# A change to a kernel

A Trainium2 kernel in raw Bass. Each change is traced through the code before it is run; then its result is given, and at the end why.

## The inputs

From the reference program:

~~~python
kernel_name = 'mk_adaln_d1_jaxref_r8_1b26e7'
~~~

The reference program's inputs, by name, type and shape:

~~~text
L0_attn_x: float32 [8, 1024, 128]
L0_attn_ln1_w: float32 [6, 128]
L0_attn_ln1_b: float32 [6, 128]
L0_attn_wq: float32 [6, 128, 128]
L0_attn_wk: float32 [6, 128, 128]
L0_attn_wv: float32 [6, 128, 128]
L0_attn_wo: float32 [6, 128, 128]
L0_attn_bo: float32 [6, 128]
L0_attn_ln2_w: float32 [6, 128]
L0_attn_ln2_b: float32 [6, 128]
L0_attn_w1: float32 [6, 128, 512]
L0_attn_w2: float32 [6, 512, 128]
L0_ffn_w_gate: float32 [352, 128]
L0_ffn_w_up: float32 [352, 128]
L0_ffn_w_down: float32 [128, 352]
L0_c: float32 [8, 128]
L0_wmod: float32 [128, 768]
~~~

## The kernel

This version passes the check below. Parts that the changes do not touch are left out, as marked.

~~~python
from contextlib import ExitStack
import numpy as np
import concourse.bass as bass
from concourse import mybir
F32 = mybir.dt.float32
F16 = mybir.dt.float16
I32 = mybir.dt.int32
ALU = mybir.AluOpType
ACT = mybir.ActivationFunctionType
AX = mybir.AxisListType
P = 128
LN_EPS = 1e-5
# ... lines 13 to 20 left out
ROW_SIZE, WEIGHT_SIZE, HIDDEN_DOWN = 2.0 ** 11, 2.0 ** 12, 2.0 ** -15
BOUND_FLOOR = 2.0 ** -60
def adaln_block(nc, x, ln1_w, ln1_b, wq, wk, wv, wo, bo, ln2_w, ln2_b, w1, w2,
                w_gate, w_up, w_down, cond, wmod, out):
    B, SEQ, D = x.shape
    DEPTH = wq.shape[0]
    HEADS = 8
    DH = D // HEADS
    HID = w1.shape[2]
    HC = HID // P
    T = SEQ // P
    W = T * D
    HALF = W // 2
    TH = T // 2
    PIECES = 2 * HC
    ITEMS = DEPTH * B
    INNER = w_gate.shape[0]
    IC = -(-INNER // P)
# ... lines 39 to 48 left out
    with ctx:
# ... lines 50 to 53 left out
        def after(eng, semaphore, value):
            if not (isinstance(value, int) and value <= 0):
                eng.wait_ge(semaphore, value)
# ... lines 57 to 59 left out
        mod_out = sb("mod_out", B * 4 * D)
        halves = sb("halves", 2 * DEPTH * HID)
        w1_hi, w1_lo, w2_hi, w2_lo = (halves[:, n * DEPTH * HID // 2:(n + 1) * DEPTH * HID // 2].bitcast(F16) for n in range(4))
        KINDS = 3 * DEPTH
# ... lines 64 to 66 left out
        downs = sb("downs", KINDS)
        ups = sb("ups", KINDS)
        mlp_up = sb("mlp_up", DEPTH)
        bo_rows = sb("bo_rows", DEPTH * D)
        ln_rows = sb("ln_rows", D, 4 * DEPTH)
        ln_cols = sb("ln_cols", 4 * DEPTH)
# ... lines 73 to 83 left out
        stage = [hidden[:, n * DEPTH * HID:(n + 1) * DEPTH * HID] for n in range(2)]
        cond_b = hidden[:, 2 * DEPTH * HID:2 * DEPTH * HID + W]
# ... lines 86 to 95 left out
        wmod_s = norm2_t[:, 0:6 * D]
# ... lines 97 to 108 left out
        ring_pair = ctx.enter_context(nc.psum_tensor("ring_pair", [P, W], F32))
        ring = [ring_pair[:, n * HALF:(n + 1) * HALF] for n in range(2)]
# ... lines 111 to 114 left out
        f_gate_bank = [ring[0][:, 0:INNER], mlp[0][:, 0:INNER]]
        f_up_bank = [ring[1][:, 0:INNER], mlp[1][:, 0:INNER]]
        def tile(buf, t):
            return buf[:, t * D:(t + 1) * D]
        def half_rows(buf, h):
            return buf[:, :].rearrange("p (c k) -> p c k", k=W)[:, :, h * HALF:(h + 1) * HALF]
        def layer_col(kind, layer):
            return ln_cols[:, bass.ds(kind * DEPTH + layer, 1)]
# ... lines 123 to 133 left out
        mod_out_done, mod_out_copied, mod_out_steps = (
            sem(n) for n in ("mod_out_done", "mod_out_copied", "mod_out_steps"))
        bound_steps, bounds_ready, bounds_turned, downs_ready, downs_done, scales_ready, weights_hi_ready, weights_ready = (
            sem(n) for n in ("bound_steps", "bounds_ready", "bounds_turned", "downs_ready", "downs_done", "scales_ready",
                             "weights_hi_ready", "weights_ready"))
        bn0_done, mean0_steps, ve0_ready, pow0_done, rstd0_ready, centred0 = (
            sem(n) for n in ("bn0_done", "mean0_steps", "ve0_ready", "pow0_done", "rstd0_ready", "centred0"))
        front_hat_ready, front_scaled, front_ready = (sem(n) for n in ("front_hat_ready", "front_scaled", "front_ready"))
# ... lines 142 to 182 left out
        def _(sp):
            sp.dma_start(cond_s[:, 0:D], cond).then_inc(cond_loaded, 16)
            sp.dma_start(wmod_s, wmod).then_inc(wmod_loaded, 16)
            for n, rows in enumerate((ln1_w, ln1_b, ln2_w, ln2_b)):
                sp.dma_start(ln_rows[n * DEPTH:(n + 1) * DEPTH, :], rows).then_inc(ln_loaded, 16)
            for b in range(2):
                sp.dma_start(x_in[:, b * W:(b + 1) * W], x_rows[b]).then_inc(x_loaded[b], 16)
            sp.dma_start(stage[0].rearrange("p (l k) -> p l k", l=DEPTH), w1.rearrange("l f h -> f l h")).then_inc(stage_loaded, 16)
            for l in range(DEPTH):
                sp.dma_start(stage[1][:, l * HID:(l + 1) * HID].rearrange("p (c o) -> p c o", c=HC),
                             w2[l].rearrange("(c p) o -> p c o", p=P)).then_inc(stage_loaded, 16)
            bo_src = bo.rearrange("l o -> (l o)").rearrange("(a k) -> a k", a=1)
            sp.dma_start(bo_rows[:, :], bo_src.to_broadcast((P, DEPTH * D))).then_inc(bo_loaded, 16)
# ... lines 196 to 213 left out
            with sp.Fori(1, DEPTH) as l:
# ... lines 215 to 220 left out
            for n, wt in enumerate((w_gate, w_up)):
# ... lines 222 to 248 left out
            for v in range(first, LAG + 1):
                emit(v, range(0, v + 1))
            with engine.Fori(LAG + 1, UNITS) as v:
                emit(v, range(0, LAG + 1))
            for v in range(UNITS, UNITS + LAG):
                emit(v, range(v - UNITS + 1, LAG + 1))
        @block.tensor
        def _(pe):
            pe.wait_ge(identity_ready, 1)
            pe.wait_ge(cond_silu, 1)
            nc.tensor.transpose(mlp[0][:, 0:B], cond_s[:, 4 * D:5 * D], identity[0:B, 0:B]).then_inc(cond_turned, 1)
            pe.wait_ge(ln_loaded, 4 * 16)
            nc.tensor.transpose(mlp[1][:, 0:4 * DEPTH], ln_rows[:, :],
                                identity[0:4 * DEPTH, 0:4 * DEPTH]).then_inc(ln_turned, 1)
            pe.wait_ge(cond_ready, 1)
            pe.wait_ge(wmod_loaded, 16)
            for b in range(B):
                o = pair[b * 2 * D // W]
                c = b * 2 * D % W
                last = nc.tensor.matmul(o[:, c:c + 2 * D], tile(cond_b, b), wmod_s[:, 0:2 * D], start=True, stop=True)
# ... lines 269 to 282 stand in the diff
            def turn_norm1(i):
                pe.wait_ge(norm1_ready, i + 1)
                after(pe, q_prob_t_ready, i)
                for t in range(T):
                    last = nc.tensor.transpose(tile(S0, t), tile(norm1, t), identity[:, :])
                last.then_inc(t1_done, 1)
            def product_k(i):
                pe.wait_ge(norm1_t_ready, i + 1)
                pe.wait_ge(wk_ready, 16 * (i // B + 1))
                after(pe, x_mid_ready, i)
                for h in range(2):
                    last = nc.tensor.matmul(S1[:, h * HALF:(h + 1) * HALF], wk_s[:, :],
                                            norm1_t[:, h * HALF:(h + 1) * HALF], start=True, stop=True)
                last.then_inc(k_done, 1)
            def product_q(i):
                pe.wait_ge(norm1_t_ready, i + 1)
                pe.wait_ge(wq_ready, 16 * (i // B + 1))
                for t in range(T):
                    last = nc.tensor.matmul(tile(S0, t), tile(norm1_t, t), wq_s[:, :], start=True, stop=True)
                last.then_inc(q_done, 1)
# ... lines 303 to 324 left out
                pe.wait_ge(q_prob_ready, i + 1)
                for t in range(T):
                    last = nc.tensor.transpose(tile(S0, t), tile(q_prob, t), identity[:, :])
                last.then_inc(q_turned, 1)
            def attend(i):
                pe.wait_ge(ctx_o_ready, i + 1)
                pe.wait_ge(q_prob_t_ready, i + 1)
                for t in range(T):
                    last = nc.tensor.matmul(tile(S1, t), tile(q_prob_t, t), ctx_o, start=True, stop=True)
                last.then_inc(attn_done, 1)
            def turn_norm2(i):
                pe.wait_ge(norm2_ready, i + 1)
                if isinstance(i, int) and i == 0:
                    pe.wait_ge(mod_out_copied, B)
                else:
                    pe.wait_ge(hidden_copied, PIECES * i)
                for t in range(T):
                    last = nc.tensor.transpose(tile(ring_pair, t), tile(norm2, t), identity[:, :])
                last.then_inc(t2_done, 1)
            def first_mlp(i, n):
# ... lines 345 to 357 stand in the diff
                h = t // TH
                o = mlp[h][:, (t % TH) * D:(t % TH + 1) * D]
                if t % TH == 0:
                    pe.wait_ge(weights_ready, 2 * DEPTH)
                    pe.wait_ge(hidden_lo_ready, 2 * i + h + 1)
                    after(pe, x_ready, 2 * (i - 1) + h + 1)
                for c in range(HC):
                    hi, lo = (w[:, bass.ds((i // B) * HID + c * D, D)] for w in (w2_hi, w2_lo))
                    rows_hi, rows_lo = (a[:, c * W + t * D:c * W + (t + 1) * D] for a in (hidden_hi, hidden_lo))
                    nc.tensor.matmul(o, rows_hi, hi, start=(c == 0), stop=False)
                    nc.tensor.matmul(o, rows_hi, lo, start=False, stop=False)
                    last = nc.tensor.matmul(o, rows_lo, hi, start=False, stop=(c == HC - 1))
                if t % TH == TH - 1:
                    last.then_inc(mlp_done, 1)
            def emit(v, stages):
                ahead, attention, norm, first, second, late = (n in stages for n in range(LAG + 1))
                a, n, f, s = v - 1, v - 2, v - 3, v - 4
                if second: second_mlp(s, 0)
                if attention: product_q(a)
                if second: second_mlp(s, 1)
                if first: first_mlp(f, 0)
                if attention: turn_k(a)
                if first: first_mlp(f, 1)
# ... lines 381 to 386 stand in the diff
                if first: first_mlp(f, 4)
                if second: second_mlp(s, 4)
                if first: first_mlp(f, 5)
                if attention: context(a)
                if attention: turn_q(a)
                if first: first_mlp(f, 6)
                if attention: context_out(a)
                if first: first_mlp(f, 7)
                if attention: attend(a)
                if second: second_mlp(s, 5)
                if ahead: turn_norm1(v)
                if norm: turn_norm2(n)
# ... lines 399 to 408 stand in the diff
            pe.wait_ge(f_w_steps, W_STEPS)
            for n in range(2):
                for c in range(IC):
                    rows = P if c < IC - 1 else REST
                    last = nc.tensor.transpose(S0[:, n * HALF + c * P:n * HALF + c * P + rows],
                                               f_w_q[0:rows, (n * IC + c) * D:(n * IC + c + 1) * D], identity[0:rows, 0:rows])
                last.then_inc(f_w_turned, 1)
            for c in range(IC):
                rows = P if c < IC - 1 else REST
                last = nc.tensor.transpose(S1[0:rows, c * D:(c + 1) * D],
                                           f_w_q[:, 2 * IC * D + c * P:2 * IC * D + c * P + rows], identity[:, :])
            last.then_inc(f_w_turned, 1)
            drain(emit, 3)
            pe.wait_ge(x_ready, 2 * ITEMS)
            pe.wait_ge(f_w_ready, 4)
            fwt_gate, fwt_up, fwt_down = f_wt[:, 0:INNER], f_wt[:, INNER:2 * INNER], f_wt[:, 2 * INNER:]
            def products(u, t):
                rows_t = f_x_q_t[:, t * P:(t + 1) * P]
                after(pe, f_act_ready, TH * u + t - 1)
                nc.tensor.matmul(f_gate_bank[t % 2], rows_t, fwt_gate, start=True, stop=True).then_inc(f_gate_done, 1)
# ... lines 429 to 451 left out
                if 2 in stages:
                    u = v - 2
                    for t in range(1, TH):
                        products(u, t)
                if 5 in stages:
                    u = v - 5
                    pe.wait_ge(f_hid_q_t_ready, TH * (u + 1))
                    after(pe, f_scaled, u)
                    for t in range(TH):
                        for c in range(IC):
                            rows = P if c < IC - 1 else REST
                            last = nc.tensor.matmul(f_down_bank[:, t * D:(t + 1) * D],
                                                    f_hid_q_t[0:rows, c * HALF + t * P:c * HALF + (t + 1) * P],
                                                    fwt_down[0:rows, c * D:(c + 1) * D], start=(c == 0), stop=(c == IC - 1))
                    last.then_inc(f_down_done, 1)
            ffn_phases(emit_ffn, pe, 2)
        @block.scalar
        def _(act):
            act.wait_ge(cond_loaded, 16)
            act.activation(cond_s[:, D:2 * D], cond_s[:, 0:D], ACT.Exp, scale=-1.0).then_inc(cond_exp, 1)
# ... lines 472 to 477 stand in the diff
                after(act, q_done, i)
                act.activation(norm1_t, S0[:, :], ACT.Identity, scale=layer_col(LN1W, i // B),
                               bias=layer_col(LN1B, i // B)).then_inc(norm1_t_ready, 1)
            def exp_k(i):
                act.wait_ge(k_max_ready, i + 1)
                after(act, k_turned, i)
                after(act, k_rec_ready, i)
                act.activation(k_exp_t, S1[:, :], ACT.Exp, bias=k_neg_max, accum_out=k_sum).then_inc(k_exp_t_ready, 1)
            def copy_k(i):
                act.wait_ge(k_turned, i + 1)
                after(act, z_done, i)
                act.activation(k_exp, S1[:, :], ACT.Copy).then_inc(k_exp_ready, 1)
            def exp_q(i):
                act.wait_ge(q_shifted, i + 1)
                after(act, q_prob_ready, i)
                act.activation(q_exp, q_shift, ACT.Exp).then_inc(q_exp_ready, 1)
            def copy_q(i):
                act.wait_ge(q_turned, i + 1)
                after(act, attn_done, i)
                act.activation(q_prob_t, S0[:, :], ACT.Copy).then_inc(q_prob_t_ready, 1)
            def normalise2(i, h):
                for t in range(h * TH, (h + 1) * TH):
# ... lines 500 to 503 left out
                    last = act.activation(tile(norm2, t), x_all[:, bass.ds((i % B) * W + t * D, D)], ACT.Identity,
                                          scale=rstd2[:, t:t + 1], bias=nmr2[:, t:t + 1])
                if h == 1:
                    last.then_inc(norm2_ready, 1)
            def second_norm_t(i):
                act.wait_ge(t2_done, i + 1)
                if isinstance(i, int) and i == 0:
                    act.wait_ge(scales_ready, 1)
                after(act, hidden_done, PIECES * i)
                act.activation(norm2_hi, ring_pair[:, :], ACT.Identity, scale=layer_col(LN2W, i // B),
                               bias=layer_col(LN2B, i // B)).then_inc(norm2_hi_ready, 1)
                act.wait_ge(scales_ready, 1)
                after(act, norm2_lo_ready, i)
                act.activation(norm2_t, ring_pair[:, :], ACT.Identity, scale=layer_col(LN2W, i // B),
                               bias=layer_col(LN2B, i // B)).then_inc(norm2_t_ready, 1)
            def copy_hidden(i, n):
                h, c = n // HC, n % HC
                act.wait_ge(hidden_done, PIECES * i + n + 1)
                if c == 0:
                    after(act, hidden_lo_ready, 2 * (i - 1) + h + 1)
                act.activation(hidden_t[:, c * W + h * HALF:c * W + (h + 1) * HALF], ring[n % 2], ACT.Copy,
                               scale=HIDDEN_DOWN).then_inc(hidden_copied, 1)
            def hidden_high(i, h):
                act.wait_ge(leaky_done, 2 * i + h + 1)
                after(act, mlp_done, 2 * (i - 1) + h + 1)
                act.activation(half_rows(hidden_hi, h), half_rows(hidden_t, h), ACT.Copy).then_inc(hidden_hi_ready, 1)
            def front_hat(b):
                for t in range(T):
                    if t == 0:
                        act.wait_ge(ln_ready, 1)
                        act.wait_ge(rstd0_ready, b + 1)
# ... lines 535 to 551 stand in the diff
                if first: copy_hidden(f, 0)
                if attention: copy_k(a)
                if attention: exp_q(a)
                if first: copy_hidden(f, 1)
                if norm: normalise2(n, 0)
                if first: copy_hidden(f, 2)
                if first: copy_hidden(f, 3)
                if norm: normalise2(n, 1)
                if first: copy_hidden(f, 4)
                if first: copy_hidden(f, 5)
                if attention: copy_q(a)
# ... lines 563 to 578 stand in the diff
            def gate_up(u, t):
                act.wait_ge(f_gate_done, TH * u + t + 1)
                if t == 0:
                    after(act, f_hid_ready, u)
                act.activation(f_act[:, t * INNER:(t + 1) * INNER], f_gate_bank[t % 2], ACT.Silu).then_inc(f_act_ready, 1)
                act.wait_ge(f_up_done, TH * u + t + 1)
                act.activation(f_up[:, t * INNER:(t + 1) * INNER], f_up_bank[t % 2], ACT.Copy).then_inc(f_up_ready, 1)
            def emit_ffn(v, stages):
                if 2 in stages:
                    u = v - 2
                    act.wait_ge(f_x_turned, u + 1)
                    after(act, f_up_done, TH * u)
                    act.activation(f_x_q_t, f_x_bank, ACT.Copy).then_inc(f_x_q_t_ready, 1)
                    gate_up(u, 0)
                if 5 in stages:
                    u = v - 5
                    for t in range(TH):
                        act.wait_ge(f_hid_turned, TH * u + t + 1)
                        if t == 0:
                            after(act, f_down_done, u)
                        to = f_hid_q_t.rearrange("p (c k) -> p c k", c=IC)[:, :, t * P:(t + 1) * P]
                        bank = f_turn_bank[t % 2].rearrange("p (c k) -> p c k", k=P)
                        act.activation(to[:, 0:IC - 1, :], bank[:, 0:IC - 1, :], ACT.Copy)
                        act.activation(to[0:REST, IC - 1, :], bank[0:REST, IC - 1, :], ACT.Copy).then_inc(f_hid_q_t_ready, 1)
                if 2 in stages:
                    gate_up(v - 2, 1)
                if 1 in stages:
                    act.wait_ge(f_x_exponent, v)
                    act.activation(f_x_m, f_x_m, ACT.Relu, scale=ROUND_MAGIC, bias=minus_magic[:, :]).then_inc(f_x_magic, 1)
# ... lines 608 to 610 left out
                if 3 in stages:
                    act.wait_ge(f_hid_exponent, v - 2)
                    act.activation(f_hid_m, f_hid_m, ACT.Relu, scale=ROUND_MAGIC, bias=minus_magic[:, :]).then_inc(f_hid_magic, 1)
                if 0 in stages:
                    for t in range(TH):
                        if t == 0:
                            act.wait_ge(scales_ready, 1)
                            act.wait_ge(f_rstd_ready, v + 1)
                            after(act, f_h_scaled, v)
                        last = act.activation(f_x_hat[:, t * D:(t + 1) * D], x_all[:, bass.ds(v * HALF + t * D, D)], ACT.Identity,
                                              scale=rstd0[:, t:t + 1], bias=nmr0[:, t:t + 1])
# ... lines 622 to 625 left out
            for n in range(2):
                act.wait_ge(f_w_turned, n + 1)
                act.activation(f_wt[:, n * INNER:(n + 1) * INNER], S0[:, n * HALF:n * HALF + INNER], ACT.Copy).then_inc(f_w_ready, 1)
            act.wait_ge(f_w_turned, 3)
            act.activation(f_wt[:, 2 * INNER:2 * INNER + (IC - 1) * D], S1[:, 0:(IC - 1) * D], ACT.Copy).then_inc(f_w_ready, 1)
            act.activation(f_wt[0:REST, 2 * INNER + (IC - 1) * D:2 * INNER + IC * D],
                           S1[0:REST, (IC - 1) * D:IC * D], ACT.Copy).then_inc(f_w_ready, 1)
            ffn_phases(emit_ffn, act, 2)
        @block.vector
        def _(dve):
# ... lines 636 to 642 left out
            nc.vector.tensor_copy(cond_b.rearrange("p (b k) -> p b k", b=B),
                                  mlp[0][:, 0:B].unsqueeze(2).to_broadcast((P, B, P))).then_inc(cond_ready, 1)
            dve.wait_ge(ln_turned, 1)
            nc.vector.tensor_copy(ln_cols[:, :], mlp[1][:, 0:4 * DEPTH]).then_inc(ln_ready, 1)
            def held(value):
                return value if isinstance(value, int) else dve.snap(value)
# ... lines 649 to 652 left out
            def sums(bn, tiles, bn_done, steps, n):
# ... lines 654 to 657 left out
                nc.vector.tensor_tensor(gap, part[:, 1], part[:, 4], ALU.subtract).then_inc(steps, 1)
# ... lines 659 to 669 left out
            def front_stats(b):
                dve.wait_ge(ln_ready, 1)
                if b < 2:
                    dve.wait_ge(x_loaded[b], 16)
                else:
                    dve.wait_ge(x_rest_loaded, 16 * (b - 1))
                after(dve, rstd0_ready, b)
                bn_rows(lambda t: x_in[:, bass.ds((b % 2) * W + t * D, D)], bn0, T, bn0_done)
                sums(bn0, T, bn0_done, mean0_steps, b)
                means(mean0, T, mean0_steps, b, sign=-1)
                variances(ve0, T, mean0_steps, ve0_ready, b)
            def front_apply(b):
                for t in range(T):
                    last = nc.vector.scalar_tensor_tensor(
                        out=x_all[:, bass.ds(b * W + t * D, D)], in0=x_in[:, bass.ds(b * W + t * D, D)],
                        scalar=mean0[:, t:t + 1], in1=mod_in[:, bass.ds(b * 2 * D + D, D)],
                        op0=ALU.add, op1=ALU.mult)
                last.then_inc(centred0, 1)
                dve.wait_ge(centred0, b + 1)
                dve.wait_ge(rstd0_ready, b + 1)
                for t in range(T):
                    last = nc.vector.scalar_tensor_tensor(
                        out=x_all[:, bass.ds(b * W + t * D, D)], in0=x_all[:, bass.ds(b * W + t * D, D)],
                        scalar=rstd0[:, t:t + 1], in1=mod_in[:, bass.ds(b * 2 * D, D)], op0=ALU.mult, op1=ALU.add)
                last.then_inc(front_ready, 1)
            def bn1_rows(i):
                dve.wait_ge(ln_ready, 1)
                if isinstance(i, int) and i < B:
# ... lines 698 to 701 left out
            def normalise1(i):
                dve.wait_ge(rstd1_ready, i + 1)
                after(dve, z_done, i)
                for t in range(T):
                    last = nc.vector.tensor_scalar(tile(norm1, t), x_all[:, bass.ds((i % B) * W + t * D, D)],
                                                   mean1[:, t:t + 1], rstd1[:, t:t + 1], ALU.subtract, ALU.mult)
# ... lines 708 to 717 left out
            def shift_q(i):
                dve.wait_ge(q_max_ready, i + 1)
                after(dve, q_exp_ready, i)
                nc.vector.tensor_tensor(heads(q_shift), heads(S0[:, :]), q_max[:, :].unsqueeze(2).to_broadcast((P, GROUPS, DH)),
                                        ALU.subtract).then_inc(q_shifted, 1)
# ... lines 723 to 769 left out
            def prepare_gates():
                dve.wait_ge(mod_out_copied, B)
                mo = mod_out[:, :].rearrange("p (b k) -> p b k", b=B)
                nc.vector.tensor_scalar(mo[:, :, 2 * D:3 * D], mo[:, :, 2 * D:3 * D], 1.0, None, ALU.add).then_inc(mod_out_steps, 1)
                for n, g in enumerate((mo[:, :, 0:D], mo[:, :, 3 * D:4 * D])):
# ... lines 775 to 784 left out
            def prepare_bounds():
                sizes = ups[:, 0:2 * DEPTH]
                norm = ln_cols[:, LN2W * DEPTH:(LN2B + 1) * DEPTH]
                nc.vector.tensor_scalar(sizes, norm, -1.0, None, ALU.mult).then_inc(bound_steps, 1)
                dve.wait_ge(stage_loaded, 16 * (DEPTH + 1))
                for n in range(2):
                    nc.vector.tensor_reduce(bounds[:, (n + 1) * DEPTH:(n + 2) * DEPTH], stage[n].rearrange("p (l k) -> p l k", l=DEPTH),
                                            AX.X, ALU.max, apply_absolute_value=True).then_inc(bound_steps, 1)
                dve.wait_ge(bound_steps, 1)
                nc.vector.tensor_tensor(sizes, sizes, norm, ALU.max).then_inc(bound_steps, 1)
                dve.wait_ge(bound_steps, 4)
                nc.vector.scalar_tensor_tensor(out=bounds[:, 0:DEPTH], in0=sizes[:, 0:DEPTH], scalar=1.01 * D ** 0.5,
                                               in1=sizes[:, DEPTH:2 * DEPTH], op0=ALU.mult, op1=ALU.add).then_inc(bounds_ready, 1)
            def power_of_two(ap):
                return nc.vector.tensor_scalar(ap.bitcast(I32), ap.bitcast(I32), EXPONENT_BITS, None, ALU.bitwise_and)
            def prepare_downs():
                dve.wait_ge(bounds_turned, 1)
                nc.vector.tensor_reduce(row_bounds[:, :], mlp[0][0:KINDS, 0:P], AX.X, ALU.max).then_inc(bound_steps, 1)
                dve.wait_ge(bound_steps, 5)
                nc.vector.tensor_scalar(row_bounds[:, :], row_bounds[:, :], BOUND_FLOOR, None, ALU.max).then_inc(bound_steps, 1)
                dve.wait_ge(bound_steps, 6)
                nc.vector.tensor_copy(down_rows[:, 0:P], row_bounds[:, :].to_broadcast((KINDS, P))).then_inc(bound_steps, 1)
                dve.wait_ge(bound_steps, 7)
                nc.vector.reciprocal(down_rows[:, P:2 * P], down_rows[:, 0:P]).then_inc(bound_steps, 1)
                dve.wait_ge(bound_steps, 8)
                power_of_two(down_rows[:, P:2 * P]).then_inc(downs_ready, 1)
            def prepare_scales():
                dve.wait_ge(downs_done, 1)
                nc.vector.tensor_copy(downs[:, :], mlp[1][:, 0:KINDS]).then_inc(bound_steps, 1)
                dve.wait_ge(bound_steps, 9)
                nc.vector.reciprocal(ups[:, :], downs[:, :]).then_inc(bound_steps, 1)
                dve.wait_ge(bound_steps, 10)
                nc.vector.tensor_scalar(ups[:, :], ups[:, :], 1.5, None, ALU.mult).then_inc(bound_steps, 1)
                dve.wait_ge(bound_steps, 11)
                power_of_two(ups[:, :]).then_inc(bound_steps, 1)
                for kind in (LN2W, LN2B):
                    col = ln_cols[:, kind * DEPTH:(kind + 1) * DEPTH]
                    nc.vector.scalar_tensor_tensor(out=col, in0=col, scalar=ROW_SIZE, in1=downs[:, 0:DEPTH],
                                                   op0=ALU.mult, op1=ALU.mult).then_inc(bound_steps, 1)
                nc.vector.tensor_scalar(downs[:, DEPTH:KINDS], downs[:, DEPTH:KINDS], WEIGHT_SIZE, None, ALU.mult).then_inc(bound_steps, 1)
                dve.wait_ge(bound_steps, 12)
                nc.vector.scalar_tensor_tensor(out=mlp_up[:, :], in0=ups[:, 0:DEPTH], scalar=1.0 / (ROW_SIZE * WEIGHT_SIZE * HIDDEN_DOWN),
                                               in1=ups[:, DEPTH:2 * DEPTH], op0=ALU.mult, op1=ALU.mult).then_inc(bound_steps, 1)
# ... lines 828 to 842 stand in the diff
                if norm:
# ... lines 844 to 849 stand in the diff
                if ahead: bn1_rows(v)
                if attention: sum_q(a)
                if ahead: sums(bn1, T, bn1_done, mean1_steps, v)
                if attention: inverse_q(a)
                if attention: scale_z(a)
                if ahead: means(mean1, T, mean1_steps, v)
                if attention: affine_z(a)
                if ahead:
                    after(dve, rstd1_ready, v)
                    variances(ve1, T, mean1_steps, ve1_ready, v)
                if first: leaky(f, 0)
# ... lines 861 to 870 stand in the diff
                    sums(bn2, T, bn2_done, mean2_steps, a)
                if ahead: max_k(v)
                if attention:
# ... lines 874 to 885 stand in the diff
            nc.vector.tensor_scalar(ca, ca, 1.0, None, ALU.add).then_inc(mod_in_ready, 1)
            dve.wait_ge(mod_in_ready, 1)
            front_apply(0)
            phases(emit, dve)
            drain(emit, 0)
            def blocks(ap):
                return ap.rearrange("p (g k) -> p g k", k=FP4_BLOCK)
            def spread(ap, n):
                return ap.unsqueeze(2).to_broadcast((P, n, FP4_BLOCK))
            def block_max(src, top):
                return nc.vector.tensor_reduce(top[:, :], blocks(src), AX.X, ALU.max, apply_absolute_value=True)
            def block_scale(top, scale):
                return nc.vector.tensor_scalar(scale[:, :], top[:, :], 1.0 / FP4_MAX, FP4_TINY, ALU.mult, ALU.max)
            def block_inverse(scale, inv):
                return nc.vector.reciprocal(inv[:, :], scale[:, :])
            def block_ties(inv):
                return nc.vector.tensor_scalar(inv[:, :], inv[:, :], -TIES_DOWN, None, ALU.mult)
            def exponent(magic, value):
                return nc.vector.tensor_scalar(magic.bitcast(I32), value.bitcast(I32), EXPONENT_BITS, None, ALU.bitwise_and)
            def lift(value, magic):
                return nc.vector.scalar_tensor_tensor(out=value, in0=magic, scalar=ROUND_MAGIC, in1=value, op0=ALU.add, op1=ALU.add)
            def lower(rounded, value, magic):
                return nc.vector.scalar_tensor_tensor(out=rounded, in0=magic, scalar=ROUND_MAGIC, in1=value, op0=ALU.add,
                                                      op1=ALU.subtract)
# ... lines 910 to 928 left out
            nc.vector.tensor_tensor(f_w_n, f_w_m, f_w_n, ALU.subtract).then_inc(f_w_steps, 1)
            dve.wait_ge(f_w_steps, 9)
            nc.vector.tensor_tensor(blocks(f_w_q), blocks(f_w_n), spread(f_w_scale[:, :], n_w), ALU.mult).then_inc(f_w_steps, 1)
            def emit_ffn(v, stages):
# ... lines 933 to 970 left out
                if 5 in stages:
# ... lines 972 to 974 left out
                    nc.vector.tensor_tensor(f_out.rearrange("p (t d) -> p t d", d=D), f_down_bank.rearrange("p (t d) -> p t d", d=D),
                                            mod_out[:, bass.ds((u // 2) * 4 * D + 3 * D, D)].unsqueeze(1).to_broadcast((P, TH, D)),
# ... lines 977 to 985 left out
                if 0 in stages:
                    dve.wait_ge(f_h_scaled, v + 1)
                    f_h_rows = f_h.rearrange("p (t d) -> p t d", d=D)
                    nc.vector.tensor_tensor(f_h_rows, f_h_rows,
                                            mod_out[:, bass.ds((v // 2) * 4 * D + D, D)].unsqueeze(1).to_broadcast((P, TH, D)),
# ... lines 991 to 1031 left out
        def _(pool):
            pool.memset(identity[:, :], 0.0).then_inc(const_steps, 1)
            pool.memset(head_mask[:, :], 1.0).then_inc(const_steps, 1)
            pool.memset(minus_half[:, :], -0.5).then_inc(const_steps, 1)
            pool.memset(minus_magic[:, :], -ROUND_MAGIC).then_inc(const_steps, 1)
            pool.wait_ge(const_steps, 4)
            pool.affine_select(out=identity[:, :], in_=identity[:, :], compare_op=ALU.not_equal, fill=1.0, base=0,
                               pattern=[[-1, P]], channel_multiplier=1).then_inc(identity_ready, 1)
            m = head_mask[:, :].rearrange("p (h d) -> p h d", d=DH)
            pool.affine_select(out=m, in_=m, compare_op=ALU.is_ge, fill=0.0, base=0,
                               pattern=[[-DH, HEADS], [0, DH]], channel_multiplier=1).then_inc(const_steps, 1)
            pool.wait_ge(const_steps, 5)
            pool.affine_select(out=m, in_=m, compare_op=ALU.is_ge, fill=0.0, base=DH - 1,
                               pattern=[[DH, HEADS], [0, DH]], channel_multiplier=-1).then_inc(mask_ready, 1)
            def root(rstd, ve, tiles, ve_count, rstd_ready):
                return pool.tensor_tensor(rstd[:, 0:tiles], ve[:, 0:tiles], minus_half[:, 0:tiles], ALU.pow).then_inc(rstd_ready, 1)
            def front_root(b):
                pool.wait_ge(ve0_ready, b + 1)
                after(pool, front_ready, b)
                root(rstd0, ve0, T, b + 1, pow0_done)
                pool.wait_ge(pow0_done, b + 1)
                pool.tensor_tensor(nmr0[:, :], mean0[:, :], rstd0[:, :], ALU.mult).then_inc(rstd0_ready, 1)
            def front_rows(b):
# ... lines 1055 to 1064 stand in the diff
                after(pool, norm1_ready, j)
                root(rstd1, ve1, T, j + 1, rstd1_ready)
            def root2(i):
                pool.wait_ge(ve2_ready, i + 1)
                after(pool, norm2_ready, i)
                root(rstd2, ve2, T, i + 1, pow2_done)
                pool.wait_ge(pow2_done, i + 1)
                pool.tensor_tensor(nmr2[:, :], mean2[:, :], rstd2[:, :], ALU.mult).then_inc(rstd2_ready, 1)
            def norm2_low(i):
                pool.wait_ge(norm2_t_ready, i + 1)
                after(pool, hidden_done, PIECES * i)
                pool.tensor_tensor(norm2_lo, norm2_t, norm2_hi, ALU.subtract).then_inc(norm2_lo_ready, 1)
            def hidden_low(i, h):
                pool.wait_ge(hidden_hi_ready, 2 * i + h + 1)
                after(pool, mlp_done, 2 * (i - 1) + h + 1)
                pool.tensor_tensor(half_rows(hidden_lo, h), half_rows(hidden_t, h), half_rows(hidden_hi, h),
                                   ALU.subtract).then_inc(hidden_lo_ready, 1)
            def normalise_q(i):
                pool.wait_ge(q_rec_ready, i + 1)
                after(pool, q_turned, i)
                pool.tensor_tensor(q_prob.rearrange("p (g d) -> p g d", d=DH), q_exp.rearrange("p (g d) -> p g d", d=DH),
                                   q_rec[:, :].unsqueeze(2).to_broadcast((P, GROUPS, DH)), ALU.mult).then_inc(q_prob_ready, 1)
            def emit(v, stages):
                ahead, attention, norm, first, second, late = (n in stages for n in range(LAG + 1))
                if first: norm2_low(v - 3)
                if norm: root2(v - 2)
# ... lines 1091 to 1100 stand in the diff
            pool.wait_ge(hidden_lo_ready, 2 * (ITEMS - 3) + 1)
            pool.wait_ge(attn_done, ITEMS)
            for n in range(2):
                c = (n * IC + IC - 1) * D
                pool.memset(f_w[REST:P, c:c + D], 0.0).then_inc(f_w_padded, 1)
            def blocks(ap):
                return ap.rearrange("p (g k) -> p g k", k=FP4_BLOCK)
            def spread(ap, n):
                return ap.unsqueeze(2).to_broadcast((P, n, FP4_BLOCK))
            def tiles(ap):
                return ap.rearrange("p (t d) -> p t d", d=D)
            def rows(u, n):
                return mod_out[:, bass.ds((u // 2) * 4 * D + n * D, D)].unsqueeze(1).to_broadcast((P, TH, D))
            def gate(u):
                pool.wait_ge(x_ready, 2 * (ITEMS - B) + u + 1)
                xu = x_all[:, bass.ds(u * HALF, HALF)]
                pool.tensor_tensor(tiles(f_g), tiles(xu), rows(u, 0), ALU.mult).then_inc(f_gated, 1)
                pool.wait_ge(x_back_loaded, 16 * (u // 2 + 1))
                pool.wait_ge(f_gated, u + 1)
                pool.tensor_tensor(xu, f_g, x_in[:, bass.ds((u % 4) * HALF, HALF)], ALU.add).then_inc(f_x1_ready, 1)
# ... lines 1121 to 1178 left out
~~~

## The check

Each version is built for the chip and then run in the instruction-level simulator with its race detector on. The run must end, and the outputs must be finite and agree with the reference within bounds. A version can fail by a data race, a semaphore race, a deadlock, NaN or inf, wrong values, a read of memory that it has not written, or a refusal by the build. The simulator fills memory that was never written with NaN and refuses most reads of bytes that still belong to an earlier tile.

## Change 1, to the kernel above

~~~diff
--- before.py
+++ after.py
@@ -269,14 +269,14 @@
                 if b % (B // 2) == B // 2 - 1:
                     last.then_inc(mod_in_done, 1)
             pe.wait_ge(mod_in_copied, 2)
-            def prepare_mod_out():
-                for b in range(B):
-                    after(pe, mod_out_copied, b - 1)
-                    nc.tensor.matmul(ring[b % 2], tile(cond_b, b), wmod_s[:, 2 * D:6 * D],
-                                     start=True, stop=True).then_inc(mod_out_done, 1)
-            def prepare_scales():
+            for b in range(B):
+                after(pe, mod_out_copied, b - 1)
+                nc.tensor.matmul(ring[b % 2], tile(cond_b, b), wmod_s[:, 2 * D:6 * D],
+                                 start=True, stop=True).then_inc(mod_out_done, 1)
+            def prepare_bounds():
                 pe.wait_ge(bounds_ready, 1)
                 nc.tensor.transpose(mlp[0][0:KINDS, 0:P], bounds[:, :], identity[:, :]).then_inc(bounds_turned, 1)
+            def prepare_downs():
                 pe.wait_ge(downs_ready, 1)
                 nc.tensor.matmul(mlp[1][:, 0:KINDS], down_rows[:, P:2 * P], identity[0:KINDS, 0:KINDS],
                                  start=True, stop=True).then_inc(downs_done, 1)
@@ -345,13 +345,13 @@
                 h, c = n // HC, n % HC
                 hi, lo = (w[:, bass.ds((i // B) * HID + c * P, P)] for w in (w1_hi, w1_lo))
                 rows_hi, rows_lo = (a[:, h * HALF:(h + 1) * HALF] for a in (norm2_hi, norm2_lo))
-                pe.wait_ge(weights_ready, 2 * DEPTH)
+                pe.wait_ge(weights_ready, DEPTH)
                 if n == 0:
                     pe.wait_ge(norm2_t_ready, i + 1)
                 after(pe, hidden_copied, PIECES * i + n - 1)
                 nc.tensor.matmul(ring[n % 2], hi, rows_hi, start=True, stop=False)
                 nc.tensor.matmul(ring[n % 2], lo, rows_hi, start=False, stop=False)
-                pe.wait_ge(weights_ready, 2 * DEPTH)
+                pe.wait_ge(weights_ready, DEPTH)
                 pe.wait_ge(norm2_lo_ready, i + 1)
                 nc.tensor.matmul(ring[n % 2], hi, rows_lo, start=False, stop=True).then_inc(hidden_done, 1)
             def second_mlp(i, t):
@@ -381,6 +381,8 @@
                 if second: second_mlp(s, 2)
                 if first: first_mlp(f, 2)
                 if attention: product_z(a)
+                if isinstance(v, int) and v == 1:
+                    prepare_bounds()
                 if first: first_mlp(f, 3)
                 if second: second_mlp(s, 3)
                 if attention: turn_z(a)
@@ -399,10 +401,8 @@
                 if second: second_mlp(s, 6)
                 if ahead: product_k(v)
                 if second: second_mlp(s, 7)
-                if isinstance(v, int) and v == 0:
-                    prepare_mod_out()
                 if isinstance(v, int) and v == 1:
-                    prepare_scales()
+                    prepare_downs()
             phases(emit, pe)
             for n in range(3):
                 drain(emit, n)
@@ -472,6 +472,9 @@
             for n in range(2):
                 act.wait_ge(mod_in_done, n + 1)
                 act.activation(mod_in[:, n * W:(n + 1) * W], pair[n][:, :], ACT.Copy).then_inc(mod_in_copied, 1)
+            for b in range(B):
+                act.wait_ge(mod_out_done, b + 1)
+                act.activation(mod_out[:, b * 4 * D:(b + 1) * 4 * D], ring[b % 2], ACT.Copy).then_inc(mod_out_copied, 1)
             act.wait_ge(ln_ready, 1)
             def first_norm_t(i):
                 act.wait_ge(t1_done, i + 1)
@@ -535,17 +538,12 @@
                     last = act.activation(x_all[:, bass.ds(b * W + t * D, D)], x_in[:, bass.ds((b % 2) * W + t * D, D)], ACT.Identity,
                                           scale=rstd0[:, t:t + 1], bias=nmr0[:, t:t + 1])
                 last.then_inc(front_hat_ready, 1)
-            def prepare_mod_out():
-                for b in range(B):
-                    act.wait_ge(mod_out_done, b + 1)
-                    act.activation(mod_out[:, b * 4 * D:(b + 1) * 4 * D], ring[b % 2], ACT.Copy).then_inc(mod_out_copied, 1)
-            def prepare_weights():
+            def prepare_weights(n):
                 act.wait_ge(scales_ready, 1)
-                for n, to in enumerate((w1_hi, w2_hi)):
-                    for l in range(DEPTH):
-                        c = (n + 1) * DEPTH + l
-                        act.activation(to[:, l * HID:(l + 1) * HID], stage[n][:, l * HID:(l + 1) * HID], ACT.Copy,
-                                       scale=downs[:, c:c + 1]).then_inc(weights_hi_ready, 1)
+                for l in range(DEPTH):
+                    c = (n + 1) * DEPTH + l
+                    act.activation((w1_hi, w2_hi)[n][:, l * HID:(l + 1) * HID], stage[n][:, l * HID:(l + 1) * HID], ACT.Copy,
+                                   scale=downs[:, c:c + 1]).then_inc(weights_hi_ready, 1)
             def emit(v, stages):
                 ahead, attention, norm, first, second, late = (n in stages for n in range(LAG + 1))
                 a, n, f = v - 1, v - 2, v - 3
@@ -563,16 +561,17 @@
                 if first: hidden_high(f, 0)
                 if first: copy_hidden(f, 6)
                 if first: copy_hidden(f, 7)
-                if isinstance(v, int) and v + 1 < B:
-                    front_hat(v + 1)
+                if isinstance(v, int) and 1 <= v < B - 2:
+                    front_hat(v + 2)
                 if ahead: first_norm_t(v)
                 if norm: second_norm_t(n)
                 if first: hidden_high(f, 1)
                 if ahead: exp_k(v)
                 if isinstance(v, int) and v == 0:
-                    prepare_mod_out()
-                if isinstance(v, int) and v == 1:
-                    prepare_weights()
+                    front_hat(2)
+                if isinstance(v, int) and v == 2:
+                    prepare_weights(0)
+                    prepare_weights(1)
             phases(emit, act)
             drain(emit, 0)
             drain(emit, 1)
@@ -828,15 +827,14 @@
                 dve.wait_ge(bound_steps, 16)
                 nc.vector.scalar_tensor_tensor(out=mlp_up[:, :], in0=mlp_up[:, :], scalar=1.0 / WEIGHT_SIZE,
                                                in1=ups[:, 2 * DEPTH:KINDS], op0=ALU.mult, op1=ALU.mult).then_inc(scales_ready, 1)
-            def prepare_weights():
-                dve.wait_ge(scales_ready, 1)
-                for n, (hi, lo) in enumerate(((w1_hi, w1_lo), (w2_hi, w2_lo))):
-                    for l in range(DEPTH):
-                        c = (n + 1) * DEPTH + l
-                        dve.wait_ge(weights_hi_ready, n * DEPTH + l + 1)
-                        nc.vector.scalar_tensor_tensor(out=lo[:, l * HID:(l + 1) * HID], in0=stage[n][:, l * HID:(l + 1) * HID],
-                                                       scalar=downs[:, c:c + 1], in1=hi[:, l * HID:(l + 1) * HID],
-                                                       op0=ALU.mult, op1=ALU.subtract).then_inc(weights_ready, 1)
+            def prepare_weights(n):
+                hi, lo = ((w1_hi, w1_lo), (w2_hi, w2_lo))[n]
+                for l in range(DEPTH):
+                    c = (n + 1) * DEPTH + l
+                    dve.wait_ge(weights_hi_ready, n * DEPTH + l + 1)
+                    nc.vector.scalar_tensor_tensor(out=lo[:, l * HID:(l + 1) * HID], in0=stage[n][:, l * HID:(l + 1) * HID],
+                                                   scalar=downs[:, c:c + 1], in1=hi[:, l * HID:(l + 1) * HID],
+                                                   op0=ALU.mult, op1=ALU.subtract).then_inc(weights_ready, 1)
             def emit(v, stages):
                 ahead, attention, norm, first, second, late = (n in stages for n in range(LAG + 1))
                 a, n, f, s = v - 1, v - 2, v - 3, v - 4
@@ -844,6 +842,8 @@
                     after(dve, rstd2_ready, n)
                     variances(ve2, T, mean2_steps, ve2_ready, n)
                 if late: add_mlp(v - 5, 1)
+                if isinstance(v, int) and 1 <= v < B - 2:
+                    front_stats(v + 2)
                 if attention: max_q(a)
                 if attention: inverse_k(a)
                 if attention: shift_q(a)
@@ -861,10 +861,13 @@
                 if attention: mask_context(a)
                 if second: add_mlp(s, 0)
                 if attention: bias_context(a)
-                if isinstance(v, int) and v + 1 < B:
-                    front_stats(v + 1)
                 if ahead: normalise1(v)
+                if isinstance(v, int) and v == 0:
+                    front_stats(1)
+                    front_apply(1)
                 if attention: add_attention(a)
+                if isinstance(v, int) and v == 1:
+                    prepare_downs()
                 if first: leaky(f, 1)
                 if attention:
                     bn2_rows(a)
@@ -874,12 +877,14 @@
                     after(dve, rstd2_ready, a)
                     means(mean2, T, mean2_steps, a, sign=-1)
                 if isinstance(v, int) and v == 0:
+                    front_stats(2)
                     prepare_bounds()
                 if isinstance(v, int) and v == 1:
                     prepare_gates()
-                    prepare_downs()
                     prepare_scales()
-                    prepare_weights()
+                if isinstance(v, int) and v == 2:
+                    prepare_weights(0)
+                    prepare_weights(1)
             front_stats(0)
             dve.wait_ge(mod_in_copied, 2)
             ca = mod_in[:, :].rearrange("p (b k) -> p b k", b=B)[:, :, D:2 * D]
@@ -1055,10 +1060,10 @@
                 xb = x_all[:, bass.ds(b * W, W)].rearrange("p (t d) -> p t d", d=D)
                 sa, ca = (mod_in[:, bass.ds(b * 2 * D + n * D, D)].unsqueeze(1).to_broadcast((P, T, D)) for n in range(2))
                 pool.wait_ge(mod_in_ready, 1)
-                pool.wait_ge(front_hat_ready, b)
+                pool.wait_ge(front_hat_ready, b - 1)
                 pool.tensor_tensor(xb, xb, ca, ALU.mult).then_inc(front_scaled, 1)
                 pool.wait_ge(mod_in_ready, 1)
-                pool.wait_ge(front_scaled, b)
+                pool.wait_ge(front_scaled, b - 1)
                 pool.tensor_tensor(xb, xb, sa, ALU.add).then_inc(front_ready, 1)
             def root1(j):
                 pool.wait_ge(ve1_ready, j + 1)
@@ -1091,10 +1096,12 @@
                 if second: hidden_low(v - 4, 1)
                 if attention: normalise_q(v - 1)
                 if ahead: root1(v)
-                if isinstance(v, int) and v + 1 < B:
-                    front_root(v + 1)
-                    front_rows(v + 1)
                 if first: hidden_low(v - 3, 0)
+                if isinstance(v, int) and v == 0:
+                    front_root(1)
+                if isinstance(v, int) and v + 2 < B:
+                    front_root(v + 2)
+                    front_rows(v + 2)
             front_root(0)
             phases(emit, pool)
             drain(emit, 0)
~~~

### Trace

1. Hunks in order.
 - PE: the mod_out matmuls (`ring`, `mod_out_done`) move from the end of v=0 to before the phases. `prepare_scales` splits into `prepare_bounds` (mlp[0]) and `prepare_downs` (mlp[1]).
 - `first_mlp`: both `weights_ready` waits drop from 2*DEPTH to DEPTH.
 - PE emit: `prepare_bounds` after product_z at v=1; `prepare_downs` at the end of v=1.
 - ACT: mod_out copies move up front; `prepare_weights(n)` moves to the end of v=2; front_hat runs two units ahead, from batch 2.
 - DVE: `prepare_weights(n)` loses its `scales_ready` wait and moves to v=2. `front_stats` moves, batch 1 gets `front_apply(1)`, and `prepare_downs` moves inside v=1.
 - Pool: front_hat_ready and front_scaled counts become b-1; front_root(1) stands alone; root and rows run for v+2.

2. Sizes. Copying `ring[b % 2]` (HALF) into 4*D columns gives HALF = 4D, so T=8. The two copies of W into mod_in give B*2D = 2W, so B=8. The stage names give LAG=5. The body of `phases` is not fully visible. The printed loops with `first` match the `ffn_phases(..., 2)` call, so the number of integer trips of `phases` rests on left-out lines.

3. Early mod_out. PE waits `mod_in_copied, 2`, then for b=0 and 1 writes both ring halves with no effective wait. For b=2 it waits mod_out_copied >= 1, and for b=7 it waits >= 6. ACT performs the two mod_in copies first, then for each b waits mod_out_done >= b+1. No cycle arises. `wmod_s` lies in norm2_t, which second_norm_t(0) writes at v=2 after waiting `t2_done, 1`; PE issues that transpose after all mod_out matmuls, and the skill's TensorE page says matmuls complete in program order. turn_norm2(0) waits `mod_out_copied, B` before it overwrites ring_pair.

4. Front pipeline coverage. DVE: stats 0, then at v=0 stats 1 and 2, then v+2 for v=1..5, which gives 3..7. ACT: hat 2 at v=0, then 3..7. Pool: root 0, 1, then 2..7; rows 2..7. The batches normalised are 0 and 1 on DVE and 2..7 on ACT, with Pool's rows after them, each once. front_rows(2) waits front_hat_ready >= 1, and the first hat is batch 2. front_rows(7) waits 6, the sixth hat. The front_scaled counts match in the same way.

5. Can front_ready be met by different increments? DVE supplies 1 and 2, Pool supplies 3..8. Pool's front_root(2) has `after(pool, front_ready, b)` with b=2, and front_rows(2) follows on Pool. The third increment is therefore strictly after the first two.

6. front_apply(1) itself. x_in is indexed b*W = 1W, the slot loaded for batch 1, and front_stats(1) waits x_loaded[1]. mod_in is complete, since `mod_in_ready` was waited for before front_apply(0). The second pass waits centred0 >= 2 and rstd0_ready >= 2. Pool's front_root(1) follows root1(0), which needs ve1_ready 1, issued by DVE earlier in v=0 than front_apply(1). front_root(1) also waits front_ready >= 1, so rstd0 is not replaced under front_apply(0).

7. Is mean0 safe as the scalar of the first front_apply(1) op? For batch 0 the wait on mod_in_ready, raised by a later DVE instruction, covers it. For batch 1 no printed wait stands between `means` and that op except inside `variances(ve0, T, mean0_steps, ...)`, whose body is left out. The vector page says a same-engine read of a fresh [P,1] statistic needs a semaphore. `variances` is handed mean0_steps, so its waits on that counter may cover the mean. This remains a risk resting on unseen lines, not a finding.

8. Reuse of mean0, rstd0 and nmr0. front_stats(2) waits rstd0_ready >= 2, after Pool has read mean0, and DVE's own reads of mean0 are covered by its wait centred0 >= 2 in front_apply(1). front_root(3) waits front_ready >= 3, raised by front_rows(2), which waited for front_hat(2), the reader of rstd0 and nmr0. front_stats(3) waits rstd0_ready >= 3. The chain holds up to b=7.

9. x_in slots. Batches 2 and up need the old slot drained before SP loads. The SP lines are left out. If they wait on front_ready, counts 1 and 2 now mean that front_apply(0) and (1) have ended, as those loads need.

10. Deadlock at v=0. DVE passes front_apply(1), then max_k(0), front_stats(2), prepare_bounds. ACT's front_hat(2) comes after exp_k(0) and waits rstd0_ready 3, from Pool's front_root(2), from ve0_ready 3. Nothing on DVE in v=0 waits for front_hat(2). At v=1, ACT's front_hat(3) waits for Pool's front_root(3), behind root1(1), behind DVE's ve1 for unit 1. DVE's work before that includes front_stats(3), whose rstd0_ready >= 3 comes from Pool's front_root(2) at v=0, and attention for unit 0, whose ACT partners copy_k, exp_q and copy_q stand ahead of front_hat(3).

11. Bounds and scales at v=1. PE's prepare_bounds waits bounds_ready, raised at DVE's v=0. DVE's prepare_downs comes after add_attention(0) and waits bounds_turned, issued by PE before attend(0). PE's prepare_downs comes last in v=1 and waits downs_ready, already issued by DVE before max_k(1). DVE's prepare_scales then waits downs_done. bound_steps keeps its order: bounds give 1..4, downs 5..8, scales 9 onward; prepare_gates uses another counter. mlp[0] and mlp[1] were last read for cond_b and ln_cols, before bounds_ready on DVE. Printed attention steps use S0 and S1; the bank of product_z is left out.

12. Weights. At v=2 ACT waits scales_ready, then raises weights_hi_ready. DVE's lo step waits weights_hi_ready >= 1, which can only follow scales_ready, so `downs` is complete without the removed wait. weights_ready 1..DEPTH are w1_lo, in DVE's strict FIFO, and each implies its w1_hi. second_mlp reads w2 and still waits 2*DEPTH.

13. The relaxed wait also used to guard stage[1], which shares `hidden`. Could copy_hidden(0, n) at v=3 overwrite stage[1] while DVE still reads it? copy_hidden(0,0) writes hidden_t columns 0:512 after hidden_done >= 1, hence after weights_ready >= DEPTH. stage[1] starts at DEPTH*HID, at least 512, and stage[0] has been consumed. hidden_t's base in `hidden` is left out; at column 0 this write is clear. The next copy, copy_hidden(0,1), already writes column W. Ahead of it on ACT stands exp_q(2), with `act.wait_ge(q_shifted, i + 1)` = 3. DVE's shift_q(2) is issued at v=3, after both prepare_weights calls of v=2, so every stage[1] read is over by FIFO completion. hidden_high and the lo half come later still. ACT's own stage[1] reads are covered by the same q_shifted wait, since DVE waits weights_hi_ready up to 2*DEPTH before shift_q(2).

14. Cycle at v=2 to 3: ACT reaches prepare_weights after exp_k(2), needing max_k(2), which DVE issues before its own prepare_weights. PE's first_mlp(0,0) waits for DVE's v=2 tail, which needs only ACT's v=2 tail. This completes.

15. Weighing. No printed line yields a certain fault. The riskiest new access is copy_hidden(0, n >= 1) over stage[1], closed by exp_q's q_shifted wait; copy_hidden(0,0) depends on hidden_t's base. What remains is the mean0 read in front_apply(1) and the SP slot waits, both on unseen lines; either would appear as a data race. The forecast is a pass.

Verdict before the run: it passes the check (chance of passing: 77 in 100).

### Result

The version passed the check.

## Why change 1 passed

A near version produced NaN or inf:

~~~text
NonfiniteError: halves has 23798 nonfinite elements, 36.3128662109375%
~~~

From that version to this one:

~~~diff
--- before.py
+++ after.py
@@ -570,6 +570,7 @@
                 if isinstance(v, int) and v == 0:
                     front_hat(2)
-                if isinstance(v, int) and v in (2, 3):
-                    prepare_weights(v - 2)
+                if isinstance(v, int) and v == 2:
+                    prepare_weights(0)
+                    prepare_weights(1)
             phases(emit, act)
             drain(emit, 0)
@@ -882,6 +883,7 @@
                     prepare_gates()
                     prepare_scales()
-                if isinstance(v, int) and v in (2, 3):
-                    prepare_weights(v - 2)
+                if isinstance(v, int) and v == 2:
+                    prepare_weights(0)
+                    prepare_weights(1)
             front_stats(0)
             dve.wait_ge(mod_in_copied, 2)
~~~

The weak place is `stage[1]`, a slice of `hidden`, which the MLP reuses from v=3. `prepare_weights(1)` must finish reading it before the writers of unit 0 arrive. Here both calls stand under `v == 2`. ACT therefore issues its `stage[1]` reads before `copy_hidden(0, 0)`. DVE's `w2_lo` reads precede `shift_q(2)`, and ACT's `exp_q(2)` waits on `q_shifted` 3 before `copy_hidden(0, 1)`. For `copy_hidden(0, 0)`, `pe.wait_ge(weights_ready, DEPTH)` proves only the `w1` half; its safety depends on where `hidden_t` begins, which is not printed.

The near version called `prepare_weights(v - 2)`, so call 1 came at the end of v=3, after all of ACT's `copy_hidden(0, n)` and `hidden_high(0, h)`. The relaxed wait let PE run `first_mlp` without `w2`, so those writers proceeded over `stage[1]`. ACT then converted activations, not weights, into F16 `w2_hi`, and the message reports nonfinite elements in `halves`, the buffer behind `w2_hi` and `w2_lo`. Likely cause of the nonfinite values: foreign or reinterpreted bits, scaled and exceeding F16; the message names no pair.

The rule comes from the code: the last reader of an aliased staging area must precede its first overwriter.

The trace in hindsight. Step 13 decided it: it asked whether `copy_hidden` could overwrite `stage[1]` before its readers ended and closed the later copies with `q_shifted`. The near version fails at exactly this overlap. Step 13 left `copy_hidden(0, 0)` resting on the unprinted base of `hidden_t`; steps 7 and 9 rested on the left-out body of `variances` and the SP lines, and step 2 on the body of `phases`. The pass settles these for the simulator's schedule and race detector only; chip behaviour was not run.

To carry over. When a wait on prepared weights is relaxed or their preparation is delayed, check on each engine that every read of the aliased staging buffer, including those for the second weight, comes before the first activation written over it.
